# A change to a kernel

A Trainium2 kernel in raw Bass. Each change is traced through the code before it is run; then its result is given, and at the end why.

## The inputs

From the reference program:

~~~python
kernel_name = 'mk_adaln_ffn_d1_seqx_r2_eb3615'
_drawn_inputs = setup_inputs
def setup_inputs(seed: int=0):
    np.random.seed(seed)
    _w = jnp.asarray
    def _rec_inputs():
        import jax
        import jax.numpy as jnp
        _rk = jax.random.key(seed)
        x = -0.0003929 + 0.9999 * jax.random.normal(jax.random.fold_in(_rk, 1), (4, 1024, 512), jnp.float32)
        _lenS = 1024 - jax.random.randint(jax.random.fold_in(_rk, 7), (4,), 0, max(1, 1024 // 4) + 1, jnp.int32)
        _lenS2 = 1024 - jax.random.randint(jax.random.fold_in(_rk, 8), (4,), 0, max(1, 1024 // 4) + 1, jnp.int32)
        itok_B_0_63 = jax.random.randint(jax.random.fold_in(_rk, 11), (4,), 0, 64, jnp.int32)
        return (x, itok_B_0_63)
    x, itok_B_0_63 = _rec_inputs()
    def _L0_cond_setup():
        import jax, jax.numpy as jnp
        import numpy as np
        NUM_CATEGORIES = 64
        INPUT_DIM = 512
        HIDDEN_DIM = 512
        B = 128
        S = 64
        key = jax.random.key(seed)
        kx, kc, kw = jax.random.split(key, 3)
        x = jax.random.normal(kx, (B, S, INPUT_DIM), dtype=jnp.float32)
        cat_ids = jax.random.randint(kc, (B,), 0, NUM_CATEGORIES, dtype=jnp.int32)
        W = 0.02 * jax.random.normal(kw, (NUM_CATEGORIES, INPUT_DIM, HIDDEN_DIM), dtype=jnp.float32)
        b = jnp.zeros((NUM_CATEGORIES, HIDDEN_DIM), dtype=jnp.float32)
        return {'x': x, 'cat_ids': cat_ids, 'W': W, 'b': b}
    _L0_cond_all = _L0_cond_setup()
    _L0_cond_in = {k: v for k, v in _L0_cond_all.items() if k in ('W', 'b')}
    del _L0_cond_all
    def _L0_ffn_setup():
        import math
        import jax, jax.numpy as jnp
        import numpy as np
        B, S, D, F, E = (8, 1024, 512, 2048, 8)
        CAPACITY_FACTOR = 1.0
        key = jax.random.key(seed)
        k1, k2, k3, k4 = jax.random.split(key, 4)
        x = jax.random.normal(k1, (B, S, D), dtype=jnp.float32)
        Wr = jax.random.normal(k2, (D, E), dtype=jnp.float32) * (1.0 / math.sqrt(D))
        W1 = jax.random.normal(k3, (E, D, F), dtype=jnp.float32) * (1.0 / math.sqrt(D))
        W2 = jax.random.normal(k4, (E, F, D), dtype=jnp.float32) * (1.0 / math.sqrt(F))
        return {'x': x, 'Wr': Wr, 'W1': W1, 'W2': W2}
    _L0_ffn_all = _L0_ffn_setup()
    _L0_ffn_in = {k: v for k, v in _L0_ffn_all.items() if k in ('Wr', 'W1', 'W2')}
    del _L0_ffn_all
    return {'x': x, 'itok_B_0_63': itok_B_0_63, 'L0_cond_W': _L0_cond_in['W'], 'L0_cond_b': _L0_cond_in['b'], 'L0_ffn_Wr': _L0_ffn_in['Wr'], 'L0_ffn_W1': _L0_ffn_in['W1'], 'L0_ffn_W2': _L0_ffn_in['W2']}
def setup_inputs(seed=0):
    import zlib
    import numpy as np
    out = dict(_drawn_inputs(seed))
    spreads = {'L0_cond_b': (0.0, 0.1)}
    factors = {}
    for name, (base, spread) in spreads.items():
        noise = np.random.default_rng([zlib.crc32(name.encode()), seed]).standard_normal(out[name].shape)
        drawn = base * np.exp(spread * noise) if base else spread * noise
        out[name] = jnp.asarray(drawn.astype(out[name].dtype))
    for name, factor in factors.items():
        out[name] = (out[name] * factor).astype(out[name].dtype)
    return out
~~~

## The kernel

This version passes the check below.

~~~python
import concourse.bass as bass
from concourse import mybir
from contextlib import ExitStack
def moe_kernel(nc, x, x_t, cat, cond_w, cond_wt, cond_b, w_r, w_1, w_2, out, h_rows):
    f32, f32r = mybir.dt.float32, mybir.dt.float32r
    bf16, f16, u32 = mybir.dt.bfloat16, mybir.dt.float16, mybir.dt.uint32
    ALU = mybir.AluOpType
    ACTF = mybir.ActivationFunctionType
    AX = mybir.AxisListType
    P = 128
    TOKENS, D = x.shape
    E = w_r.shape[1]
    F = w_1.shape[2]
    CATS = cond_w.shape[0]
    BATCH = cat.shape[1]
    CAP = TOKENS // E
    DK = D // P
    CH = 512
    TPC = CH // P
    NCH = TOKENS // CH
    NT = TOKENS // P
    CPB = NCH // BATCH
    SB = CAP // P
    FT = F // P
    QF = CH // P
    QN = F // CH
    HI, LO = 0, 1
    ROUTE = [3, 5, 7, 9] + [TPC * (c - 1) for c in range(4, NCH)]
    CHOOSE = [n + 1 for n in ROUTE]
    PLACE = [n + 2 for n in ROUTE]
    FILL = [n + 4 for n in ROUTE]
    PRODUCT = [ROUTE[CPB * b] - (2 if b > 1 else 1) for b in range(BATCH)]
    SPLIT_X = [None, (1, 1, 2, 2), (4, 4, 5, 5), (6, 6, 7, 7)] + [range(TPC * (c - 2), TPC * (c - 1)) for c in range(4, NCH)]
    SPLIT_W = [None, (4, 5, 6, 6)] + [tuple(2 * TPC * (b - 1) + n for n in (1, 3, 3, 4)) for b in range(2, BATCH)]
    KEEP_FIRST, KEEP_GATHER, KEEP_BLOCK = 22, 20, 2
    SPLIT_W1 = [NT - 8, NT - 5]
    SPLIT_W2 = [NT - 4, NT - 2]
    Q = 6
    SKIP = 2 * TOKENS
    ctx = ExitStack()
    with ctx:
        def sb(name, shape, dt):
            return ctx.enter_context(nc.sbuf_tensor(name, shape, dt))
        def sem(name):
            return ctx.enter_context(nc.semaphore(name))
        stage = sb("stage", [P, 4, DK, CH], f32)
        w1s = sb("w1_split", [P, 2, 2, DK, CH], f32r)
        w2s = sb("w2_split", [P, 2, 2, DK, CH], f32r)
        xts = sb("xt_split", [P, 4, 2, DK, CH], f32r)
        hts = xts[:, 2, 0, :, :].rearrange("p (r s) c -> p r s c", r=2)
        rows = sb("rows", [P, 2, TPC, D], f32)
        b_rows = sb("b_rows", [P, BATCH, D], f32)
        select = sb("select", [P, 2, TPC, CAP], bf16)
        logits_t = sb("logits_t", [16, 2, CH], f32)
        ident = sb("ident", [P, P], f32)
        iota_c = sb("iota_c", [P, CAP], f16)
        before = sb("before", [P, P], bf16)
        ones = sb("ones", [P, P], bf16)
        wr16 = sb("wr16", [P, DK, 16], f32)
        b_col = sb("b_col", [P, BATCH, DK], f32)
        cat_sb = sb("cat_sb", [1, BATCH], mybir.dt.int32)
        m_split = sb("m_split", [P, DK, 16], f32r)
        bias16 = sb("bias16", [16, 2], f32)
        zeros = sb("zeros", [P, CH], bf16)
        first_e = sb("first_e", [P, TPC, E], f32)
        lg = sb("lg", [P, TPC, E], f32)
        top = sb("top", [P, TPC], f32)
        diff = sb("diff", [P, 2, TPC, E], f32)
        score = sb("score", [P, TPC, E], f32)
        best = sb("best", [P, TPC], f32)
        onehot = sb("onehot", [P, 2, TPC, E], bf16)
        count = sb("count", [P, 2, E], bf16)
        added = sb("added", [P, E], f32)
        expo = sb("expo", [P, 2, TPC, E], f32)
        total = sb("total", [P, TPC], f32)
        prob = sb("prob", [P, TPC], f32)
        rest = sb("rest", [P, TPC], f32)
        payload = sb("payload", [P, NT, Q], bf16)
        packed = sb("packed", [P, 2, TPC, E, Q], bf16)
        ranks = sb("ranks", [P, TPC, E], f32)
        rank = sb("rank", [P, TPC], f32)
        table = sb("table", [P, SB, E, Q], f32)
        tok_f = sb("tok_f", [P, E, SB], f32)
        hole = sb("hole", [P, E, SB], f32)
        tok_all = sb("tok_all", [P, E, SB], u32)
        put_all = sb("put_all", [P, E, SB], u32)
        p_low = sb("p_low", [P, E, SB], f32)
        p_all = sb("p_all", [P, E, SB], f32)
        p_cur = sb("p_cur", [P, SB], f32)
        y_ps = ctx.enter_context(nc.psum_tensor("y_ps", [P, SB, D], f32))
        acc_ps = ctx.enter_context(nc.psum_tensor("acc_ps", [P, 2, CH], f32))
        tp_ps = ctx.enter_context(nc.psum_tensor("tp_ps", [P, 2, CH], f32))
        cond_ps = [acc_ps[:, 0, :], acc_ps[:, 1, :], tp_ps[:, 1, :]]
        table_ps = y_ps[:, 0, 0:SB * E * Q].rearrange("p (s n) -> p s n", s=SB)
        tok_ps = y_ps[:, 1, 0:TPC * 16].rearrange("p (t s) -> p t s", t=TPC)
        rank_ps = y_ps[:, 2, 0:TPC * E]
        m_ps = y_ps[:, 3, 0:DK * E].rearrange("p (m e) -> p m e", m=DK)
        bias_ps = y_ps[0:16, 3, DK * E:DK * E + 1]
        s_cat = sem("cat_loaded")
        s_const = sem("small_loaded")
        s_wr0 = sem("wr_zeroed")
        s_brow = [sem(f"bias_rows{b}_loaded") for b in range(BATCH)]
        s_x0 = [sem(f"first_xt_block{k}") for k in range(DK)]
        s_w0 = [sem(f"first_cond_block{k}") for k in range(DK)]
        s_stage = [sem(f"stage{n}_full") for n in range(4)]
        s_mask = sem("masks_made")
        s_m = sem("m_product_done")
        s_msplit = sem("m_split_done")
        s_xhi = sem("xt_hi_done")
        s_xlo = sem("xt_lo_done")
        s_whi = sem("cond_hi_done")
        s_wlo = sem("cond_lo_done")
        s_lt = sem("logits_t_done")
        s_ltc = sem("logits_t_copied")
        s_lg = sem("logits_done")
        s_diff = sem("diff_done")
        s_exp = sem("exp_done")
        s_oh = sem("onehot_done")
        s_rank = sem("rank_done")
        s_sel = sem("select_done")
        s_tab = sem("table_step_done")
        s_dve = sem("vector_chain")
        s_acc = sem("acc_full")
        s_accf = sem("acc_free")
        s_hlast = sem("last_h_stored")
        s_hst = [sem(f"h_stored{n}") for n in range(2)]
        s_keep = sem("x_copied")
        s_idx = sem("tables_ready")
        s_hhi = sem("hidden_hi_done")
        s_w1hi = sem("w1_hi_done")
        s_w1lo = sem("w1_lo_done")
        s_w2hi = sem("w2_hi_done")
        s_w2lo = sem("w2_lo_done")
        s_tp = sem("xe_transposed")
        s_xehi = sem("xe_hi_done")
        s_xelo = sem("xe_lo_done")
        s_f2 = sem("outputs_full")
        s_pcur = sem("p_cur_done")
        s_y = sem("y_ps_read")
        s_hg = [sem(f"h_gathered{n}") for n in range(SB)]
        s_rows = sem("h_rows_here")
        s_xg = sem("x_gathered")
        s_put = sem("scattered")
        A_LOADS = [BATCH, BATCH - 1, BATCH - 1, BATCH]
        w1_v = w_1.rearrange("e (k p) f -> p e k f", p=P)
        w2_v = w_2.rearrange("e (q k p) d -> p (e q) k d", p=P, k=DK)
        xt_v = x_t.rearrange("(k p) n -> p k n", p=P)
        h_v = h_rows.rearrange("(c t p) d -> p c t d", p=P, t=TPC)
        block = ctx.enter_context(nc.Block())
        @block.sync
        def _(sp):
            def load_w1(e, q, slot):
                sp.dma_start(stage[:, slot, :, :],
                             w1_v[:, bass.ds(e, 1), :, q * CH:(q + 1) * CH].rearrange("p o k f -> p (o k) f")
                             ).then_inc(s_stage[slot], 16)
            def load_w2(n, slot):
                sp.dma_start(stage[:, 2 + slot, :, :],
                             w2_v[:, bass.ds(n, 1), :, :].rearrange("p o k d -> p (o k) d")
                             ).then_inc(s_stage[2 + slot], 16)
            sp.dma_start(cat_sb[0:1, :], cat).then_inc(s_cat, 16)
            sp.wait_ge(s_cat, 16)
            cats = [sp.value_load(cat_sb[0:1, b:b + 1], min_val=0, max_val=CATS - 1) for b in range(BATCH)]
            def cond_view(b):
                return cond_w[bass.ds(cats[b], 1), :, :].rearrange("o (k p) h -> p (o k) h", p=P)
            for k in range(DK):
                sp.dma_start(stage[:, 1, k, :], cond_view(0)[:, k, :]).then_inc(s_w0[k], 16)
            def load_cond_wt(b):
                sp.dma_start(stage[:, 0, :, :], cond_wt[bass.ds(cats[b], 1), :, :].rearrange(
                    "o (p k) d -> p (o k) d", p=P)).then_inc(s_stage[0], 16)
            def load_xt(c):
                sp.dma_start(stage[:, 2 + c % 2, :, :], xt_v[:, :, c * CH:(c + 1) * CH]
                             ).then_inc(s_stage[2 + c % 2], 16)
            def copy_x(b):
                n = TOKENS // BATCH
                sp.dma_start(out[b * n:(b + 1) * n, :], x[b * n:(b + 1) * n, :]).then_inc(s_keep, 16)
            load_xt(1)
            def load_bias_rows(b):
                sp.dma_start(b_rows[:, b, :], cond_b[bass.ds(cats[b], 1), :].to_broadcast([P, D])
                             ).then_inc(s_brow[b], 16)
            load_bias_rows(0)
            load_cond_wt(0)
            sp.wait_ge(s_wr0, 1)
            sp.dma_start(wr16[:, :, 0:E], w_r.rearrange("(p k) e -> p k e", p=P)).then_inc(s_const, 16)
            for b in range(BATCH):
                sp.dma_start(b_col[:, b, :], cond_b[bass.ds(cats[b], 1), :].rearrange("o (p k) -> p (o k)", p=P)
                             ).then_inc(s_const, 16)
            for b in range(1, BATCH):
                sp.wait_ge(s_xlo, DK * (CPB * b - 1))
                load_xt(CPB * b)
                sp.wait_ge(s_wlo, DK * b)
                sp.dma_start(stage[:, 1, :, :], cond_view(b)).then_inc(s_stage[1], 16)
                sp.wait_ge(s_m, b)
                load_cond_wt(b)
                sp.wait_ge(s_xlo, DK * CPB * b)
                load_xt(CPB * b + 1)
                load_bias_rows(b)
                copy_x(b)
            sp.wait_ge(s_m, BATCH)
            load_w1(0, 0, 0)
            sp.wait_ge(s_xlo, DK * (NCH - 1))
            load_w2(0, 0)
            sp.wait_ge(s_wlo, DK * BATCH)
            load_w1(0, 1, 1)
            sp.wait_ge(s_xlo, DK * NCH)
            load_w2(1, 1)
            copy_x(0)
            for t in range(TPC):
                sp.wait_ge(s_accf, TPC * (NCH - 1) + t + 1)
                sp.dma_start(h_v[:, NCH - 1, t, :], rows[:, (NCH - 1) % 2, t, :]).then_inc(s_hlast, 16)
            def load_later(e, q):
                later = q + 2
                sp.wait_ge(s_w1lo, e * (2 * QN) + 2 * (q + 1))
                load_w1(e + later // QN, later % QN, q % 2)
                sp.wait_ge(s_w2lo, e * (2 * QN) + 2 * (q + 1))
                load_w2(e * QN + later, q % 2)
            for s in range(SB):
                sp.wait_ge(s_hg[s], 16)
            with sp.Fori(0, E - 1) as e:
                for q in range(QN):
                    load_later(e, q)
            for q in range(QN - 2):
                load_later(E - 1, q)
            sp.wait_ge(s_w1lo, 2 * (E * QN - 1))
            sp.sem_inc(s_stage[0], 16)
            sp.wait_ge(s_w2lo, 2 * (E * QN - 1))
            sp.sem_inc(s_stage[2], 16)
        @block.gpsimd
        def _(pool):
            nc.gpsimd.memset(ones[:, :], 1.0).then_inc(s_mask, 1)
            nc.gpsimd.memset(zeros[:, :], 0.0).then_inc(s_mask, 1)
            nc.gpsimd.memset(wr16[:, :, :], 0.0).then_inc(s_wr0, 1)
            nc.gpsimd.memset(ident[:, :], 0.0).then_inc(s_mask, 1)
            nc.gpsimd.memset(before[:, :], 1.0).then_inc(s_mask, 1)
            nc.gpsimd.memset(payload[:, :, :], 1.0).then_inc(s_mask, 1)
            nc.gpsimd.memset(count[:, 0, :], 0.0).then_inc(s_mask, 1)
            pool.wait_ge(s_mask, 6)
            nc.gpsimd.affine_select(out=ident[:, :], in_=ident[:, :], compare_op=ALU.not_equal, fill=1.0,
                                    base=0, pattern=[[-1, P]], channel_multiplier=1).then_inc(s_mask, 1)
            nc.gpsimd.affine_select(out=before[:, :], in_=before[:, :], compare_op=ALU.is_gt, fill=0.0,
                                    base=0, pattern=[[1, P]], channel_multiplier=-1).then_inc(s_mask, 1)
            nc.gpsimd.iota(iota_c[:, :], pattern=[[1, CAP]], base=0, channel_multiplier=0,
                           allow_small_or_imprecise_dtypes=True).then_inc(s_mask, 1)
            nc.gpsimd.iota(first_e[:, :, :], pattern=[[0, TPC], [-1, E]], base=E, channel_multiplier=0,
                           allow_small_or_imprecise_dtypes=True).then_inc(s_mask, 1)
            nc.gpsimd.iota(payload[:, :, 0], pattern=[[1, NT]], base=0, channel_multiplier=0,
                           allow_small_or_imprecise_dtypes=True).then_inc(s_mask, 1)
            nc.gpsimd.iota(payload[:, :, 1], pattern=[[0, NT]], base=0, channel_multiplier=1,
                           allow_small_or_imprecise_dtypes=True).then_inc(s_mask, 1)
            for c in range(NCH - 1):
                pool.wait_ge(s_accf, TPC * (c + 1))
                pool.dma_start(h_v[:, c, :, :], rows[:, c % 2, :, :]).then_inc(s_hst[c % 2], 16)
            def gather(which, source, e, done):
                for s in range(SB):
                    pool.indirect_dma_start(
                        out=rows[:, which, s, :], out_offset=None, in_=source,
                        in_offset=bass.IndirectOffsetOnAxis(ap=tok_all[:, e, s:s + 1], axis=0),
                        bounds_check=TOKENS - 1, oob_is_err=False).then_inc(done[s], 16)
            pool.wait_ge(s_idx, 1)
            pool.wait_ge(s_hst[0], 16 * (NCH // 2))
            pool.wait_ge(s_hst[1], 16 * (NCH // 2 - 1))
            pool.wait_ge(s_hlast, 16 * TPC)
            gather(0, h_rows, 0, s_hg)
            gather(1, x, 0, [s_xg] * SB)
            pool.wait_ge(s_tp, DK)
            gather(0, h_rows, 1, s_hg)
            pool.wait_ge(s_keep, 16 * BATCH)
            for e in range(E):
                for s in range(SB):
                    pool.wait_ge(s_hg[s], 16 * min(e + 2, E))
                pool.sem_inc(s_rows, 1)
                if e + 2 < E:
                    pool.wait_ge(s_tp, DK * (e + 2))
                    gather(0, h_rows, e + 2, s_hg)
                for s in range(SB):
                    pool.wait_ge(s_y, SB * e + s + 2)
                    pool.indirect_dma_start(
                        out=out, out_offset=bass.IndirectOffsetOnAxis(ap=put_all[:, e, s:s + 1], axis=0),
                        in_=rows[:, 1, s, :], in_offset=None,
                        bounds_check=TOKENS - 1, oob_is_err=False).then_inc(s_put, 16)
                pool.wait_ge(s_put, 16 * SB * (e + 1))
                if e + 1 < E:
                    gather(1, x, e + 1, [s_xg] * SB)
        @block.scalar
        def _(act):
            def split_xt(c, k):
                if c == 0:
                    act.wait_ge(s_x0[k], 16)
                else:
                    slot = 2 + c % 2
                    act.wait_ge(s_stage[slot], 16 * ((c + 1) // 2))
                if c >= 4:
                    act.wait_ge(s_acc, TPC * (c - 3))
                nc.scalar.activation(xts[:, c % 4, HI, k, :], stage[:, 2 + c % 2, k, :], ACTF.Copy
                                     ).then_inc(s_xhi, 1)
            def split_cond(b, k):
                if b == 0:
                    act.wait_ge(s_w0[k], 16)
                else:
                    act.wait_ge(s_stage[1], 16 * b)
                if b >= 2:
                    act.wait_ge(s_acc, TPC * CPB * (b - 1))
                nc.scalar.activation(w2s[:, b % 2, HI, k, :], stage[:, 1, k, :], ACTF.Copy
                                     ).then_inc(s_whi, 1)
            def copy_logits(c):
                act.wait_ge(s_msplit, c // CPB + 1)
                act.wait_ge(s_lt, c + 1)
                if c >= 2:
                    act.wait_ge(s_lg, c - 1)
                nc.scalar.activation(logits_t[:, c % 2, :], tp_ps[0:16, 0, :], ACTF.Identity,
                                     bias=bias16[:, (c // CPB) % 2:(c // CPB) % 2 + 1]).then_inc(s_ltc, 1)
            def exps(c):
                act.wait_ge(s_diff, c + 1)
                nc.scalar.activation(expo[:, c % 2, :, :], diff[:, c % 2, :, :], ACTF.Exp).then_inc(s_exp, 1)
            def split_w1(half, stage_count, slot):
                act.wait_ge(s_stage[slot], stage_count)
                ks = slice(2 * half, 2 * half + 2)
                nc.scalar.activation(w1s[:, slot, HI, ks, :], stage[:, slot, ks, :], ACTF.Copy
                                     ).then_inc(s_w1hi, 1)
            def split_w2(half, stage_count, slot):
                act.wait_ge(s_stage[2 + slot], stage_count)
                ks = slice(2 * half, 2 * half + 2)
                nc.scalar.activation(w2s[:, slot, HI, ks, :], stage[:, 2 + slot, ks, :], ACTF.Copy
                                     ).then_inc(s_w2hi, 1)
            for k in range(DK):
                act.dma_start(stage[:, 2, k, :], xt_v[:, k, 0:CH]).then_inc(s_x0[k], 16)
            for k in range(DK):
                split_xt(0, k)
            for k in range(DK):
                split_cond(0, k)
            for n in range(NT):
                for c in range(1, NCH):
                    for k in range(DK):
                        if SPLIT_X[c][k] == n:
                            split_xt(c, k)
                for b in range(1, BATCH):
                    for k in range(DK):
                        if SPLIT_W[b][k] == n:
                            split_cond(b, k)
                if n in ROUTE:
                    copy_logits(ROUTE.index(n))
                if n in CHOOSE:
                    exps(CHOOSE.index(n))
                if n in SPLIT_W1:
                    split_w1(SPLIT_W1.index(n), 16 * (A_LOADS[0] + 1), 0)
                if n in SPLIT_W2:
                    split_w2(SPLIT_W2.index(n), 16 * (A_LOADS[2] + 1), 0)
            def split_xe(n, par, k, bank):
                act.wait_ge(s_tp, n + 1)
                nc.scalar.activation(xts[:, par, HI, k, :], bank, ACTF.Copy).then_inc(s_xehi, 1)
            for k in range(DK):
                split_xe(k, 0, k, y_ps[:, k, :])
            with act.Fori(0, E // 2) as pair:
                for par in range(2):
                    for j in range(FT):
                        q, m = j // QF, j % QF
                        tile = pair * (2 * FT) + par * FT + j
                        act.wait_ge(s_acc, NT + 1 + tile)
                        nc.scalar.activation(hts[:, j % 2, HI, :], acc_ps[:, j % 2, :], ACTF.Relu
                                             ).then_inc(s_hhi, 1)
                        slot = (q + 1) % 2
                        full = pair * (16 * QN) + 16 * ((par * QN + q + 1) // 2 + 1)
                        if m < 2:
                            split_w1(m, full + 16 * A_LOADS[slot], slot)
                        else:
                            split_w2(m - 2, full + 16 * A_LOADS[2 + slot], slot)
                        if FT // 2 - 2 <= j < FT // 2 - 2 + DK:
                            k = j - (FT // 2 - 2)
                            split_xe(pair * (2 * DK) + (par + 1) * DK + k, 1 - par, k, tp_ps[:, k % 2, :])
        @block.vector
        def _(dve):
            chained = [0]
            def then(ins):
                chained[0] += 1
                ins.then_inc(s_dve, 1)
                dve.wait_ge(s_dve, chained[0])
            def split_xt(c, k):
                dve.wait_ge(s_xhi, DK * c + k + 1)
                nc.vector.tensor_tensor(xts[:, c % 4, LO, k, :], stage[:, 2 + c % 2, k, :],
                                        xts[:, c % 4, HI, k, :].bitcast(f32), ALU.subtract).then_inc(s_xlo, 1)
            def split_cond(b, k):
                dve.wait_ge(s_whi, DK * b + k + 1)
                nc.vector.tensor_tensor(w2s[:, b % 2, LO, k, :], stage[:, 1, k, :],
                                        w2s[:, b % 2, HI, k, :].bitcast(f32), ALU.subtract).then_inc(s_wlo, 1)
            def split_m(b):
                dve.wait_ge(s_m, b + 1)
                then(nc.vector.tensor_copy(m_split[:, :, 0:E], m_ps))
                nc.vector.tensor_tensor(m_split[:, :, E:2 * E], m_ps, m_split[:, :, 0:E].bitcast(f32),
                                        ALU.subtract)
                if b >= 2:
                    dve.wait_ge(s_ltc, CPB * (b - 1))
                nc.vector.tensor_copy(bias16[:, b % 2:b % 2 + 1], bias_ps).then_inc(s_msplit, 1)
            def store_h(c, t):
                n = TPC * c + t
                if t == 0 and c >= 2:
                    dve.wait_ge(s_hst[c % 2], 16 * (c // 2))
                dve.wait_ge(s_acc, n + 1)
                if n % (TPC * CPB) == 0:
                    dve.wait_ge(s_brow[c // CPB], 16)
                nc.vector.tensor_tensor(rows[:, c % 2, t, :], cond_ps[n % 3], b_rows[:, c // CPB, :],
                                        ALU.add).then_inc(s_accf, 1)
            def wide(v):
                return v.unsqueeze(2).to_broadcast([P, TPC, E])
            def choose(c):
                par = c % 2
                dve.wait_ge(s_lg, c + 1)
                then(nc.vector.tensor_reduce(lg[:, :, :], tok_ps.rearrange("p t (s e) -> p t e s", s=2),
                                             AX.X, ALU.add))
                then(nc.vector.tensor_reduce(top[:, :], lg[:, :, :], AX.X, ALU.max))
                if c >= 2:
                    dve.wait_ge(s_exp, c - 1)
                chained[0] += 1
                nc.vector.tensor_tensor(diff[:, par, :, :], lg[:, :, :], wide(top[:, :]), ALU.subtract
                                        ).then_inc(s_diff, 1)
                chained[0] -= 1
                dve.wait_ge(s_diff, c + 1)
                then(nc.vector.scalar_tensor_tensor(score[:, :, :], diff[:, par, :, :], 0.0, first_e[:, :, :],
                                                    ALU.is_equal, ALU.mult))
                then(nc.vector.tensor_reduce(best[:, :], score[:, :, :], AX.X, ALU.max))
                then(nc.vector.tensor_tensor(onehot[:, par, :, :], score[:, :, :], wide(best[:, :]), ALU.is_equal))
                then(nc.vector.tensor_reduce(added[:, :], onehot[:, par, :, :].rearrange("p t e -> p e t"),
                                             AX.X, ALU.add))
                nc.vector.tensor_tensor(count[:, 1 - par, :], count[:, par, :], added[:, :], ALU.add
                                        ).then_inc(s_oh, 1)
            def place(c):
                par = c % 2
                tiles = slice(TPC * c, TPC * (c + 1))
                dve.wait_ge(s_exp, c + 1)
                then(nc.vector.tensor_reduce(total[:, :], expo[:, par, :, :], AX.X, ALU.add))
                then(nc.vector.reciprocal(prob[:, :], total[:, :]))
                then(nc.vector.tensor_copy(payload[:, tiles, 3], prob[:, :]))
                then(nc.vector.tensor_tensor(rest[:, :], prob[:, :], payload[:, tiles, 3], ALU.subtract))
                then(nc.vector.tensor_copy(payload[:, tiles, 4], rest[:, :]))
                then(nc.vector.tensor_tensor(payload[:, tiles, 5], rest[:, :], payload[:, tiles, 4], ALU.subtract))
                if c >= 2:
                    dve.wait_ge(s_tab, c - 1)
                nc.vector.tensor_tensor(packed[:, par, :, :, :],
                                        onehot[:, par, :, :].unsqueeze(3).to_broadcast([P, TPC, E, Q]),
                                        payload[:, tiles, :].unsqueeze(2).to_broadcast([P, TPC, E, Q]),
                                        ALU.mult)
                dve.wait_ge(s_rank, c + 1)
                then(nc.vector.tensor_tensor(ranks[:, :, :], rank_ps.rearrange("p (t e) -> p t e", t=TPC),
                                             onehot[:, par, :, :], ALU.mult))
                then(nc.vector.tensor_reduce(rank[:, :], ranks[:, :, :], AX.X, ALU.add))
                for t in range(TPC):
                    last = nc.vector.tensor_scalar(select[:, par, t, :], iota_c[:, :], rank[:, t:t + 1], None,
                                                   ALU.is_equal)
                last.then_inc(s_sel, 1)
            def split_w1(half, count, slot):
                dve.wait_ge(s_w1hi, count)
                ks = slice(2 * half, 2 * half + 2)
                nc.vector.tensor_tensor(w1s[:, slot, LO, ks, :], stage[:, slot, ks, :],
                                        w1s[:, slot, HI, ks, :].bitcast(f32), ALU.subtract).then_inc(s_w1lo, 1)
            def split_w2(half, count, slot):
                dve.wait_ge(s_w2hi, count)
                ks = slice(2 * half, 2 * half + 2)
                nc.vector.tensor_tensor(w2s[:, slot, LO, ks, :], stage[:, 2 + slot, ks, :],
                                        w2s[:, slot, HI, ks, :].bitcast(f32), ALU.subtract).then_inc(s_w2lo, 1)
            def make_tables():
                by_e = "p s e -> p e s"
                dve.wait_ge(s_tab, NCH)
                then(nc.vector.tensor_copy(table[:, :, :, :].rearrange("p s e q -> p s (e q)"),
                                           table_ps))
                then(nc.vector.scalar_tensor_tensor(tok_f[:, :, :], table[:, :, :, 0].rearrange(by_e), float(P),
                                                    table[:, :, :, 1].rearrange(by_e), ALU.mult, ALU.add))
                then(nc.vector.tensor_copy(tok_all[:, :, :], tok_f[:, :, :]))
                then(nc.vector.tensor_scalar(hole[:, :, :], table[:, :, :, 2].rearrange(by_e), -float(SKIP),
                                             float(SKIP), ALU.mult, ALU.add))
                then(nc.vector.tensor_tensor(put_all[:, :, :], tok_f[:, :, :], hole[:, :, :], ALU.add))
                then(nc.vector.tensor_tensor(p_low[:, :, :], table[:, :, :, 4].rearrange(by_e),
                                             table[:, :, :, 5].rearrange(by_e), ALU.add))
                nc.vector.tensor_tensor(p_all[:, :, :], table[:, :, :, 3].rearrange(by_e), p_low[:, :, :],
                                        ALU.add).then_inc(s_idx, 1)
            for k in range(DK):
                split_xt(0, k)
            for k in range(DK):
                split_cond(0, k)
            for n in range(NT):
                store_h(n // TPC, n % TPC)
                if n == 0:
                    dve.wait_ge(s_mask, 12)
                for c in range(1, NCH):
                    for k in range(DK):
                        if SPLIT_X[c][k] == n:
                            split_xt(c, k)
                for b in range(1, BATCH):
                    for k in range(DK):
                        if SPLIT_W[b][k] == n:
                            split_cond(b, k)
                if n in CHOOSE:
                    choose(CHOOSE.index(n))
                if n in PLACE:
                    place(PLACE.index(n))
                if n in PRODUCT:
                    split_m(PRODUCT.index(n))
                if n in SPLIT_W1:
                    split_w1(SPLIT_W1.index(n), SPLIT_W1.index(n) + 1, 0)
                if n in SPLIT_W2:
                    split_w2(SPLIT_W2.index(n), SPLIT_W2.index(n) + 1, 0)
                if n == FILL[-1] + 1:
                    make_tables()
            def split_xe(n, par, k, bank):
                dve.wait_ge(s_xehi, n + 1)
                nc.vector.tensor_tensor(xts[:, par, LO, k, :], bank,
                                        xts[:, par, HI, k, :].bitcast(f32), ALU.subtract).then_inc(s_xelo, 1)
            for k in range(DK):
                split_xe(k, 0, k, y_ps[:, k, :])
            dve.wait_ge(s_idx, 1)
            dve.sem_inc(s_y, 1)
            with dve.Fori(0, E // 2) as pair:
                for par in range(2):
                    e = pair * 2 + par
                    for j in range(FT):
                        q, m = j // QF, j % QF
                        tile = pair * (2 * FT) + par * FT + j
                        dve.wait_ge(s_hhi, tile + 1)
                        nc.vector.scalar_tensor_tensor(hts[:, j % 2, LO, :], acc_ps[:, j % 2, :], 0.0,
                                                       hts[:, j % 2, HI, :].bitcast(f32), ALU.max, ALU.subtract
                                                       ).then_inc(s_accf, 1)
                        slot = (q + 1) % 2
                        halves = pair * (4 * QN) + 2 * (par * QN + q + 1)
                        if m < 2:
                            split_w1(m, halves + m + 1, slot)
                        else:
                            split_w2(m - 2, halves + m - 1, slot)
                        if FT // 2 - 2 <= j < FT // 2 - 2 + DK:
                            k = j - (FT // 2 - 2)
                            split_xe(pair * (2 * DK) + (par + 1) * DK + k, 1 - par, k, tp_ps[:, k % 2, :])
                    dve.wait_ge(s_y, e * SB + 1)
                    nc.vector.tensor_copy(p_cur[:, :], p_all[:, bass.ds(e, 1), :].rearrange("p o s -> p (o s)")
                                          ).then_inc(s_pcur, 1)
                    dve.wait_ge(s_pcur, e + 1)
                    dve.wait_ge(s_xg, e * 64 + 64)
                    for s in range(SB):
                        dve.wait_ge(s_f2, e * SB + s + 1)
                        nc.vector.scalar_tensor_tensor(rows[:, 1, s, :], y_ps[:, s, :], p_cur[:, s:s + 1],
                                                       rows[:, 1, s, :], ALU.mult, ALU.add).then_inc(s_y, 1)
        @block.tensor
        def _(pe):
            PARTS = ((HI, HI), (HI, LO), (LO, HI))
            def m_product(b):
                pe.wait_ge(s_stage[0], 16 * (b + 1))
                if b == 0:
                    pe.wait_ge(s_const, 16 * (BATCH + 1))
                else:
                    pe.wait_ge(s_msplit, b)
                for m in range(DK):
                    for k in range(DK):
                        nc.tensor.matmul(m_ps[:, m, :], stage[:, 0, k, m * P:(m + 1) * P], wr16[:, k, 0:E],
                                         start=(k == 0), stop=(k == DK - 1))
                for k in range(DK):
                    last = nc.tensor.matmul(bias_ps, wr16[:, k, :], b_col[:, b, k:k + 1],
                                            start=(k == 0), stop=(k == DK - 1))
                last.then_inc(s_m, 1)
            def route(c):
                pe.wait_ge(s_msplit, c // CPB + 1)
                pe.wait_ge(s_xlo, DK * (c + 1))
                if c >= 1:
                    pe.wait_ge(s_ltc, c)
                for k in range(DK):
                    for part in (HI, LO):
                        last = nc.tensor.matmul(tp_ps[0:16, 0, :], m_split[:, k, :], xts[:, c % 4, part, k, :],
                                                start=(k == 0 and part == HI), stop=(k == DK - 1 and part == LO))
                last.then_inc(s_lt, 1)
            def by_token(c):
                pe.wait_ge(s_ltc, c + 1)
                if c >= 1:
                    pe.wait_ge(s_oh, c)
                for t in range(TPC):
                    last = nc.tensor.transpose(tok_ps[:, t, :], logits_t[:, c % 2, t * P:(t + 1) * P],
                                               ident[0:16, 0:16])
                last.then_inc(s_lg, 1)
            def rank_of(c):
                pe.wait_ge(s_oh, c + 1)
                if c >= 1:
                    pe.wait_ge(s_sel, c)
                nc.tensor.matmul(rank_ps, before[:, :], onehot[:, c % 2, :, :].rearrange("p t e -> p (t e)"),
                                 start=True, stop=False)
                for t in range(TPC - 1):
                    later = TPC - 1 - t
                    nc.tensor.matmul(rank_ps[:, (t + 1) * E:], ones[:, :],
                                     onehot[:, c % 2, t:t + 1, :].to_broadcast([P, later, E]),
                                     start=False, stop=False)
                nc.tensor.matmul(rank_ps, ones[:, :],
                                 count[:, c % 2, :].unsqueeze(1).to_broadcast([P, TPC, E]),
                                 start=False, stop=True).then_inc(s_rank, 1)
            def fill_table(c):
                pe.wait_ge(s_sel, c + 1)
                for t in range(TPC):
                    for s in range(SB):
                        last = nc.tensor.matmul(table_ps[:, s, :], select[:, c % 2, t, s * P:(s + 1) * P],
                                                packed[:, c % 2, t, :, :].rearrange("p e q -> p (e q)"),
                                                start=False, stop=(c, t, s) == (NCH - 1, TPC - 1, SB - 1))
                last.then_inc(s_tab, 1)
            def open_table():
                nc.tensor.matmul(table_ps.rearrange("p s n -> p (s n)"), ones[:, :], zeros[:, 0:SB * E * Q],
                                 start=True, stop=False)
            def cond_tile(c, t):
                n = TPC * c + t
                if t == 0 and n > 0:
                    pe.wait_ge(s_xlo, DK * (c + 1))
                    pe.wait_ge(s_wlo, DK * (c // CPB + 1))
                if n >= 3:
                    pe.wait_ge(s_accf, n - 2)
                for k in range(DK):
                    if n == 0:
                        pe.wait_ge(s_wlo, k + 1)
                    for a, w in PARTS:
                        last = nc.tensor.matmul(cond_ps[n % 3], xts[:, c % 4, a, k, t * P:(t + 1) * P],
                                                w2s[:, (c // CPB) % 2, w, k, :],
                                                start=(k == 0 and (a, w) == (HI, HI)),
                                                stop=(k == DK - 1 and (a, w) == (LO, HI)))
                last.then_inc(s_acc, 1)
            def keep_warm(times):
                for _ in range(times):
                    nc.tensor.matmul(acc_ps[:, 1, :], ones[:, :], zeros[:, :], start=True, stop=True)
            pe.wait_ge(s_mask, 2)
            keep_warm(KEEP_FIRST)
            for n in range(NT):
                cond_tile(n // TPC, n % TPC)
                if n == 0:
                    pe.wait_ge(s_mask, 12)
                    open_table()
                if n in FILL:
                    fill_table(FILL.index(n))
                if n in PRODUCT:
                    m_product(PRODUCT.index(n))
                if n in ROUTE:
                    route(ROUTE.index(n))
                if n in CHOOSE:
                    by_token(CHOOSE.index(n))
                if n in PLACE:
                    rank_of(PLACE.index(n))
            def transpose_block(bank, s, k):
                return nc.tensor.transpose(bank[:, s * P:(s + 1) * P], rows[:, 0, s, k * P:(k + 1) * P], ident[:, :])
            pe.wait_ge(s_accf, NT)
            keep_warm(KEEP_GATHER)
            for s in range(SB):
                pe.wait_ge(s_hg[s], 16)
                for k in range(DK):
                    last = transpose_block(y_ps[:, k, :], s, k)
                    if s == SB - 1:
                        last.then_inc(s_tp, 1)
                if s < SB - 1:
                    keep_warm(KEEP_BLOCK)
            with pe.Fori(0, E // 2) as pair:
                for par in range(2):
                    def second(j):
                        slot, kk = (j // QF) % 2, j % QF
                        tile = pair * (2 * FT) + par * FT + j
                        if kk == 0:
                            pe.wait_ge(s_w2lo, pair * (4 * QN) + 2 * (par * QN + j // QF + 1))
                        if j == 0:
                            pe.wait_ge(s_y, pair * (2 * SB) + par * SB + 1)
                        pe.wait_ge(s_accf, NT + 1 + tile)
                        for s in range(SB):
                            for a, w in PARTS:
                                last = nc.tensor.matmul(y_ps[:, s, :], hts[:, j % 2, a, s * P:(s + 1) * P],
                                                        w2s[:, slot, w, kk, :],
                                                        start=(j == 0 and (a, w) == (HI, HI)),
                                                        stop=(j == FT - 1 and (a, w) == (LO, HI)))
                            if j == FT - 1:
                                last.then_inc(s_f2, 1)
                    for j in range(FT):
                        slot, jj = (j // QF) % 2, j % QF
                        tile = pair * (2 * FT) + par * FT + j
                        if jj == 0:
                            pe.wait_ge(s_w1lo, pair * (4 * QN) + 2 * (par * QN + j // QF + 1))
                        pe.wait_ge(s_accf, NT - 1 + tile)
                        for k in range(DK):
                            if j == 0:
                                pe.wait_ge(s_xelo, pair * (2 * DK) + par * DK + k + 1)
                            for w, a in PARTS:
                                last = nc.tensor.matmul(acc_ps[:, j % 2, :], w1s[:, slot, w, k, jj * P:(jj + 1) * P],
                                                        xts[:, par, a, k, :],
                                                        start=(k == 0 and (w, a) == (HI, HI)),
                                                        stop=(k == DK - 1 and (w, a) == (LO, HI)))
                        last.then_inc(s_acc, 1)
                        if FT // 2 - 2 <= j < FT // 2 - 2 + DK:
                            k = j - (FT // 2 - 2)
                            if k == 0:
                                pe.wait_ge(s_rows, pair * 2 + par + 1)
                            pe.wait_ge(s_xelo, pair * (2 * DK) + (par + 1) * DK + k - 1)
                            for s in range(SB):
                                last = transpose_block(tp_ps[:, k % 2, :], s, k)
                            last.then_inc(s_tp, 1)
                        if j >= 1:
                            second(j - 1)
                    second(FT - 1)
def kernel(**inputs):
    import numpy as np
    import concourse.bacc as bacc
    from concourse.bass_utils import run_bass_kernel_spmd
    x = np.ascontiguousarray(inputs["x"])
    batch, seq, width = x.shape
    x = x.reshape(batch * seq, width)
    arrays = {
        "x": x,
        "x_t": np.ascontiguousarray(x.T),
        "cat": np.ascontiguousarray(inputs["itok_B_0_63"]).reshape(1, batch),
        "cond_w": np.ascontiguousarray(inputs["L0_cond_W"]),
        "cond_wt": np.ascontiguousarray(np.transpose(inputs["L0_cond_W"], (0, 2, 1))),
        "cond_b": np.ascontiguousarray(inputs["L0_cond_b"]),
        "w_r": np.ascontiguousarray(inputs["L0_ffn_Wr"]),
        "w_1": np.ascontiguousarray(inputs["L0_ffn_W1"]),
        "w_2": np.ascontiguousarray(inputs["L0_ffn_W2"]),
    }
    nc = bacc.Bacc("TRN2", target_bir_lowering=False, num_devices=1)
    args = [nc.dram_tensor(n, a.shape, mybir.dt.from_np(a.dtype), kind="ExternalInput").ap()
            for n, a in arrays.items()]
    out = nc.dram_tensor("out", x.shape, mybir.dt.float32, kind="ExternalOutput").ap()
    h_rows = nc.dram_tensor("h_rows", x.shape, mybir.dt.float32).ap()
    moe_kernel(nc, *args, out, h_rows)
    r = run_bass_kernel_spmd(nc, [arrays], core_ids=[0])
    return r.results[0]["out"].reshape(batch, seq, width)
~~~

## The check

Each version is built for the chip and then run in the instruction-level simulator with its race detector on. The run must end, and the outputs must be finite and agree with the reference within bounds. A version can fail by a data race, a semaphore race, a deadlock, NaN or inf, wrong values, a read of memory that it has not written, or a refusal by the build. The simulator fills memory that was never written with NaN and refuses most reads of bytes that still belong to an earlier tile. The race detector takes semaphore waits and drains, with what follows from them, as order. Queue order serves between TensorE's matmuls and transposes, except in the row-tile case below; on another engine it does not order a compute instruction's write after an earlier compute instruction's read, whatever the distance. It also counts as data races, when nothing orders them, two engines on one PSUM bank and 32-partition quadrant, reads included; two matmuls from different row tiles of one tiling mode into one bank and quadrant; and two Pool instructions in which different Q7 cores both read or both write the same 16 partitions, the cores being counted from each operand's start partition. A wait on an engine's compute instruction covers its earlier compute instructions. Most reads of SBUF or PSUM bytes last written under another tensor's name are refused, padding included.

## Change 1, to the kernel above

~~~diff
--- before.py
+++ after.py
@@ -37,6 +37,9 @@
     SPLIT_W2 = [NT - 4, NT - 2]
     Q = 6
     SKIP = 2 * TOKENS
+    G = 32
+    NG = CAP // G
+    NQ = P // G
     ctx = ExitStack()
     with ctx:
         def sb(name, shape, dt):
@@ -85,6 +88,9 @@
         tok_all = sb("tok_all", [P, E, SB], u32)
         put_all = sb("put_all", [P, E, SB], u32)
         p_low = sb("p_low", [P, E, SB], f32)
+        part = sb("part", [P, 1], f32)
+        spread_w = sb("spread_w", [P, NQ, NQ, G], f32)
+        idx_all = sb("idx_all", [P, E, NG], u32)
         p_all = sb("p_all", [P, E, SB], f32)
         p_cur = sb("p_cur", [P, SB], f32)
         y_ps = ctx.enter_context(nc.psum_tensor("y_ps", [P, SB, D], f32))
@@ -94,6 +100,7 @@
         table_ps = y_ps[:, 0, 0:SB * E * Q].rearrange("p (s n) -> p s n", s=SB)
         tok_ps = y_ps[:, 1, 0:TPC * 16].rearrange("p (t s) -> p t s", t=TPC)
         rank_ps = y_ps[:, 2, 0:TPC * E]
+        idx_ps = y_ps[:, 1, 0:NQ * E * SB].rearrange("p (q e s) -> p q e s", q=NQ, e=E)
         m_ps = y_ps[:, 3, 0:DK * E].rearrange("p (m e) -> p m e", m=DK)
         bias_ps = y_ps[0:16, 3, DK * E:DK * E + 1]
         s_cat = sem("cat_loaded")
@@ -126,6 +133,9 @@
         s_hst = [sem(f"h_stored{n}") for n in range(2)]
         s_keep = sem("x_copied")
         s_idx = sem("tables_ready")
+        s_spread = sem("slots_spread")
+        s_quart = sem("quarter_tables_ready")
+        s_hq = sem("h_quarters_gathered")
         s_hhi = sem("hidden_hi_done")
         s_w1hi = sem("w1_hi_done")
         s_w1lo = sem("w1_lo_done")
@@ -145,6 +155,8 @@
         w1_v = w_1.rearrange("e (k p) f -> p e k f", p=P)
         w2_v = w_2.rearrange("e (q k p) d -> p (e q) k d", p=P, k=DK)
         xt_v = x_t.rearrange("(k p) n -> p k n", p=P)
+        h_parts = h_rows.rearrange("n (a d) -> (n a) d", a=NQ)
+        h_quart = rows[:, 0, :, :].rearrange("p t d -> p (t d)")
         h_v = h_rows.rearrange("(c t p) d -> p c t d", p=P, t=TPC)
         block = ctx.enter_context(nc.Block())
         @block.sync
@@ -246,6 +258,9 @@
                            allow_small_or_imprecise_dtypes=True).then_inc(s_mask, 1)
             nc.gpsimd.iota(payload[:, :, 1], pattern=[[0, NT]], base=0, channel_multiplier=1,
                            allow_small_or_imprecise_dtypes=True).then_inc(s_mask, 1)
+            pool.wait_ge(s_mask, 12)
+            nc.gpsimd.tensor_copy(spread_w[:, :, :, :], ident[:, :].rearrange("p (q g) -> p q g", q=NQ)
+                                  .unsqueeze(2).to_broadcast([P, NQ, NQ, G])).then_inc(s_mask, 1)
             for c in range(NCH - 1):
                 pool.wait_ge(s_accf, TPC * (c + 1))
                 pool.dma_start(h_v[:, c, :, :], rows[:, c % 2, :, :]).then_inc(s_hst[c % 2], 16)
@@ -255,6 +270,12 @@
                         out=rows[:, which, s, :], out_offset=None, in_=source,
                         in_offset=bass.IndirectOffsetOnAxis(ap=tok_all[:, e, s:s + 1], axis=0),
                         bounds_check=TOKENS - 1, oob_is_err=False).then_inc(done[s], 16)
+            def gather_quarters(e):
+                for t in range(NG):
+                    pool.indirect_dma_start(
+                        out=h_quart[:, t * P:(t + 1) * P], out_offset=None, in_=h_parts,
+                        in_offset=bass.IndirectOffsetOnAxis(ap=idx_all[:, e, t:t + 1], axis=0),
+                        bounds_check=NQ * TOKENS - 1, oob_is_err=False).then_inc(s_hq, 16)
             pool.wait_ge(s_idx, 1)
             pool.wait_ge(s_hst[0], 16 * (NCH // 2))
             pool.wait_ge(s_hst[1], 16 * (NCH // 2 - 1))
@@ -262,15 +283,15 @@
             gather(0, h_rows, 0, s_hg)
             gather(1, x, 0, [s_xg] * SB)
             pool.wait_ge(s_tp, DK)
-            gather(0, h_rows, 1, s_hg)
+            pool.wait_ge(s_quart, 1)
+            gather_quarters(1)
             pool.wait_ge(s_keep, 16 * BATCH)
             for e in range(E):
-                for s in range(SB):
-                    pool.wait_ge(s_hg[s], 16 * min(e + 2, E))
+                pool.wait_ge(s_hq, 16 * NG * min(e + 1, E - 1))
                 pool.sem_inc(s_rows, 1)
                 if e + 2 < E:
                     pool.wait_ge(s_tp, DK * (e + 2))
-                    gather(0, h_rows, e + 2, s_hg)
+                    gather_quarters(e + 2)
                 for s in range(SB):
                     pool.wait_ge(s_y, SB * e + s + 2)
                     pool.indirect_dma_start(
@@ -396,7 +417,9 @@
                 dve.wait_ge(s_acc, n + 1)
                 if n % (TPC * CPB) == 0:
                     dve.wait_ge(s_brow[c // CPB], 16)
-                nc.vector.tensor_tensor(rows[:, c % 2, t, :], cond_ps[n % 3], b_rows[:, c // CPB, :],
+                nc.vector.tensor_tensor(rows[:, c % 2, t, :].rearrange("p (r b) -> p b r", b=DK),
+                                        cond_ps[n % 3].rearrange("p (b r) -> p b r", b=DK),
+                                        b_rows[:, c // CPB, :].rearrange("p (b r) -> p b r", b=DK),
                                         ALU.add).then_inc(s_accf, 1)
             def wide(v):
                 return v.unsqueeze(2).to_broadcast([P, TPC, E])
@@ -470,6 +493,9 @@
                                              table[:, :, :, 5].rearrange(by_e), ALU.add))
                 nc.vector.tensor_tensor(p_all[:, :, :], table[:, :, :, 3].rearrange(by_e), p_low[:, :, :],
                                         ALU.add).then_inc(s_idx, 1)
+            for a in range(NQ):
+                last = nc.vector.memset(part[a * G:(a + 1) * G, :], float(a))
+            then(last)
             for k in range(DK):
                 split_xt(0, k)
             for k in range(DK):
@@ -477,7 +503,7 @@
             for n in range(NT):
                 store_h(n // TPC, n % TPC)
                 if n == 0:
-                    dve.wait_ge(s_mask, 12)
+                    dve.wait_ge(s_mask, 13)
                 for c in range(1, NCH):
                     for k in range(DK):
                         if SPLIT_X[c][k] == n:
@@ -502,10 +528,17 @@
                 dve.wait_ge(s_xehi, n + 1)
                 nc.vector.tensor_tensor(xts[:, par, LO, k, :], bank,
                                         xts[:, par, HI, k, :].bitcast(f32), ALU.subtract).then_inc(s_xelo, 1)
+            dve.wait_ge(s_spread, 1)
+            nc.vector.tensor_scalar(idx_all[:, :, :].rearrange("p e (s q) -> p q e s", q=NQ), idx_ps, float(NQ),
+                                    part[:, 0:1], ALU.mult, ALU.add).then_inc(s_quart, 1)
             for k in range(DK):
                 split_xe(k, 0, k, y_ps[:, k, :])
             dve.wait_ge(s_idx, 1)
             dve.sem_inc(s_y, 1)
+            h_blocks = h_quart.rearrange("p (t j b) -> p b t j", b=DK, j=G)
+            def transpose_chunk(k):
+                nc.vector.transpose(tp_ps[:, k % 2, :].rearrange("p (t j) -> p t j", j=G), h_blocks[:, k, :, :]
+                                    ).then_inc(s_tp, 1)
             with dve.Fori(0, E // 2) as pair:
                 for par in range(2):
                     e = pair * 2 + par
@@ -524,6 +557,9 @@
                             split_w2(m - 2, halves + m - 1, slot)
                         if FT // 2 - 2 <= j < FT // 2 - 2 + DK:
                             k = j - (FT // 2 - 2)
+                            if k == 0:
+                                dve.wait_ge(s_rows, pair * 2 + par + 1)
+                            transpose_chunk(k)
                             split_xe(pair * (2 * DK) + (par + 1) * DK + k, 1 - par, k, tp_ps[:, k % 2, :])
                     dve.wait_ge(s_y, e * SB + 1)
                     nc.vector.tensor_copy(p_cur[:, :], p_all[:, bass.ds(e, 1), :].rearrange("p o s -> p (o s)")
@@ -618,7 +654,7 @@
             for n in range(NT):
                 cond_tile(n // TPC, n % TPC)
                 if n == 0:
-                    pe.wait_ge(s_mask, 12)
+                    pe.wait_ge(s_mask, 13)
                     open_table()
                 if n in FILL:
                     fill_table(FILL.index(n))
@@ -631,9 +667,19 @@
                 if n in PLACE:
                     rank_of(PLACE.index(n))
             def transpose_block(bank, s, k):
-                return nc.tensor.transpose(bank[:, s * P:(s + 1) * P], rows[:, 0, s, k * P:(k + 1) * P], ident[:, :])
+                return nc.tensor.transpose(bank[:, s * P:(s + 1) * P], rows[:, 0, s, :].rearrange(
+                    "p (r b) -> p b r", b=DK)[:, k, :], ident[:, :])
+            def spread(q):
+                return nc.tensor.matmul(idx_ps[:, q, :, :].rearrange("p e s -> p (e s)"),
+                                        spread_w[:, q, :, :].rearrange("p a g -> p (a g)"),
+                                        tok_f[:, :, :].rearrange("p e s -> p (e s)"), start=True, stop=True)
+            pe.wait_ge(s_idx, 1)
+            for q in range(NQ):
+                last = spread(q)
+            last.then_inc(s_spread, 1)
             pe.wait_ge(s_accf, NT)
             keep_warm(KEEP_GATHER)
+            pe.wait_ge(s_quart, 1)
             for s in range(SB):
                 pe.wait_ge(s_hg[s], 16)
                 for k in range(DK):
@@ -675,14 +721,6 @@
                                                         start=(k == 0 and (w, a) == (HI, HI)),
                                                         stop=(k == DK - 1 and (w, a) == (LO, HI)))
                         last.then_inc(s_acc, 1)
-                        if FT // 2 - 2 <= j < FT // 2 - 2 + DK:
-                            k = j - (FT // 2 - 2)
-                            if k == 0:
-                                pe.wait_ge(s_rows, pair * 2 + par + 1)
-                            pe.wait_ge(s_xelo, pair * (2 * DK) + (par + 1) * DK + k - 1)
-                            for s in range(SB):
-                                last = transpose_block(tp_ps[:, k % 2, :], s, k)
-                            last.then_inc(s_tp, 1)
                         if j >= 1:
                             second(j - 1)
                     second(FT - 1)
~~~

### Trace

1. Hunks in order, with D=512, E=8, DK=4, TPC=SB=4, NT=32, FT=16.
 - Constants G=32, NG=16, NQ=4.
 - New SBUF tensors `part`, `spread_w`, `idx_all`; new PSUM view `idx_ps` (y_ps bank 1, columns 0..127).
 - Semaphores `s_spread`, `s_quart`, `s_hq`; views `h_parts` (16384 x 128) and `h_quart` ([P, 2048] over `rows[:, 0]`).
 - Pool: a `spread_w` copy takes s_mask to 13; `gather_quarters` replaces the h gathers for experts 1..7.
 - Vector: `store_h` permutes columns; `part` memsets; `idx_all`; `transpose_chunk` increments s_tp.
 - PE: s_mask wait 13, strided `transpose_block`, `spread`, an s_quart wait; the in-loop transposes go, with their s_rows and s_xelo waits.

2. Space. Old total per partition: stage, w1s and w2s 98304; xts 65536; rows 16384; b_rows and select 16384; logits_t 4096; sum 200704. The small tensors add about 7688, giving 208392. New: part 4, spread_w 2048, idx_all 512, so 210956. The usable space is about 208 KiB (224-16), leaving about 1,900 bytes. Rounding some ten 16-byte tensors up to 32 costs under 200. It fits, with a narrow margin.

3. s_mask. Six memsets, two affine_selects and four iotas make 12. `pool.wait_ge(s_mask, 12)` precedes the copy, so `ident` is finished; the copy makes 13. `ident` viewed p q g, unsqueezed at 2, broadcasts to [P,4,4,32], four dimensions, all SBUF. PE passes 13 at n=0, long before `spread`. All increments come from Pool.

4. `store_h`. Output "p (r b) -> p b r" with b=4 puts column b*128+r at position 4r+b; both inputs use "(b r) -> b r" and have shape [P,4,128]. The h stores copy whole rows, so DRAM rows are permuted the same way. Expert 0's `transpose_block` picks "(r b) -> b r"[:, k, :], which recovers columns k*128+r. That matches w1's "(k p)". Correct.

5. Is the index right? `spread_w[p', q, a, g]` = ident[p', 32q+g], so the output at partition 32a+g is tok_f[32q+g, e, s]. Times 4 plus part (a) gives row token*4+a of `h_parts`. `idx_all` is written through "(s q)", so t = 4s+q, and slot s*128+32q+g = 32t+g. Part a holds positions 128a..128a+127, meaning r = 32a..32a+31 with b = 0..3. The maximum index is 4095*4+3 = 16383, equal to the bound. The integers are small and one product per sum is nonzero, so fp32 is exact. Unfilled slots give token 0, still within bounds.

6. Order around `idx_ps`. PE waits s_idx, whose vector instruction follows every `choose` read of tok_ps in bank 1 (the last at n=25). `tok_f` is complete by then. Each q starts and stops in its own 32 columns, so clearing the bank's bits harms nothing. Vector waits s_spread before reading; PE waits s_quart before `transpose_block` overwrites bank 1. `part` is written in four 32-partition memsets, and `then(last)` waits. The order make_tables, spread, idx_all contains no cycle: PE's cond loop needs nothing from the late vector code.

7. Gathers. `gather_quarters(1)` follows s_tp >= 4 (PE finished reading rows[0], after waiting for its gathers) and s_quart. It issues 16 DMAs of +16 = 256. Pool at e=0 waits 256, at e=3 1024, at e=7 1792 = 7*256. At every wait all issued DMAs are included, since the next batch is issued afterward. The 16 destinations are disjoint column ranges. The h_rows stores were waited for through s_hst and s_hlast. s_hg now ends at 16 each; its remaining waits ask 16.

8. Block transpose content. `h_blocks[:, k]` is [P, t=16, j=32], element offset t*128+4j+k. Partition 32a+g holds slot 32t+g, column k*128+32a+j. Swapping each 32x32 block gives partition 32a+j, column 32t+g. That is feature k*128+partition, slot = column, as xts needs. VectorE transposes 32x32 blocks, and the Trainium skill's PSUM page lets it write PSUM with 4-byte dtypes; the output is fp32. The transpose table names only SBUF as its destination, so a builder restriction is not fully excluded.

9. Can s_tp, now incremented by two engines, be met by the wrong one? PE makes 1..4. Vector's first is after s_rows >= 1, which Pool gives after waiting s_tp >= 4. Thus the sources are ordered. Vector makes 8 during expert 0 and 4(e+2) during expert e, as Pool asks before overwriting rows[0]; ACT's n+1 also agrees.

10. tp_ps reuse, the riskiest. Queue order does not protect a vector write after a vector read. At k=2 (j=8) transpose writes bank 0, read by vector `split_xe` k=0 at j=6. Does s_hhi close it? PE's tile 8 waits only for tile 6's vector result, which precedes that read, so no. But `split_xe` k=1 waits s_xehi; ACT gave it after s_tp from transpose k=1; that vector instruction follows `split_xe` k=0. A wait on it covers the earlier read, so k=2 is ordered. Likewise k=3 after the k=1 read through transpose k=2. The next expert's k=0 and k=1 come after transpose k=3 and later vector results waited through PE and ACT. ACT's read of bank k%2 is done at the same s_xehi wait. The vector read after its own transpose is ordered by the same chain.

11. First use of tp_ps: bank 0 was read by ACT in `copy_logits`, bank 1 by `store_h`; PE's wait s_accf >= 32 and then s_acc and s_hhi order both before pair 0's j=6.

12. Waits removed with the PE block. Does ACT's write of xts[1-par] still follow PE's reads of it in the previous expert? ACT at j=6 has waited s_acc NT+1+tile, and those matmuls come later on PE. Vector's LO write follows s_xehi. PE no longer touches tp_ps or rows[0] in the loop, so its s_rows and s_xelo waits protected nothing else.

13. Deadlock. Vector at expert e, j=6 waits s_rows e+1. Pool reaches it after s_y up to 4e+1, given at the end of expert e-1, and after its puts. Pool then waits s_tp from vector's four transposes, each advanced by ACT. At e=7 Pool increments without a new gather, and vector transposes stale but finite rows whose result is unused. The last trip ends.

14. Weighing: numbers, counts and orders all close. The riskiest new access is the vector write of tp_ps over its own earlier read, closed by `dve.wait_ge(s_xehi, n + 1)` of the preceding chunk. The remaining doubts are the builder's treatment of a strided fp32 transpose into PSUM and the narrow space margin. The forecast is a pass.

Verdict before the run: it passes the check (chance of passing: 80 in 100).

### Result

The version passed the check. It also gave the right result on a Trainium2 chip.

## Why change 1 passed

A near version failed with a data race:

~~~text
RaceCondition: Serialization hazard (Pool instruction with Q7 core 2 writing SBUF partitions 32-47 then Pool instruction with Q7 core 0 writing SBUF partitions 32-47): the earlier instruction is Pool instruction #11 and engine Pool is only synchronized with Pool instructions through #4 when the current instruction issues; two Q7 cores both reading, or both writing, the same 16 SBUF partitions at the same time can corrupt data and hang the Pool engine (seen on trn2 hardware). Make the Pool engine wait for the earlier instruction's completion before it issues the current one.
Earlier instruction:
[cut]
~~~

From that version to this one:

~~~diff
--- before.py
+++ after.py
@@ -246,6 +246,4 @@
             nc.gpsimd.memset(payload[:, :, :], 1.0).then_inc(s_mask, 1)
             nc.gpsimd.memset(count[:, 0, :], 0.0).then_inc(s_mask, 1)
-            for a in range(NQ):
-                nc.gpsimd.memset(part[a * G:(a + 1) * G, :], float(a)).then_inc(s_mask, 1)
             pool.wait_ge(s_mask, 6)
             nc.gpsimd.affine_select(out=ident[:, :], in_=ident[:, :], compare_op=ALU.not_equal, fill=1.0,
@@ -261,5 +259,5 @@
             nc.gpsimd.iota(payload[:, :, 1], pattern=[[0, NT]], base=0, channel_multiplier=1,
                            allow_small_or_imprecise_dtypes=True).then_inc(s_mask, 1)
-            pool.wait_ge(s_mask, 12 + NQ)
+            pool.wait_ge(s_mask, 12)
             nc.gpsimd.tensor_copy(spread_w[:, :, :, :], ident[:, :].rearrange("p (q g) -> p q g", q=NQ)
                                   .unsqueeze(2).to_broadcast([P, NQ, NQ, G])).then_inc(s_mask, 1)
@@ -290,7 +288,6 @@
             pool.wait_ge(s_keep, 16 * BATCH)
             for e in range(E):
-                if e + 1 < E:
-                    pool.wait_ge(s_hq, 16 * NG * (e + 1))
-                    pool.sem_inc(s_rows, 1)
+                pool.wait_ge(s_hq, 16 * NG * min(e + 1, E - 1))
+                pool.sem_inc(s_rows, 1)
                 if e + 2 < E:
                     pool.wait_ge(s_tp, DK * (e + 2))
@@ -497,4 +494,7 @@
                 nc.vector.tensor_tensor(p_all[:, :, :], table[:, :, :, 3].rearrange(by_e), p_low[:, :, :],
                                         ALU.add).then_inc(s_idx, 1)
+            for a in range(NQ):
+                last = nc.vector.memset(part[a * G:(a + 1) * G, :], float(a))
+            then(last)
             for k in range(DK):
                 split_xt(0, k)
@@ -504,5 +504,5 @@
                 store_h(n // TPC, n % TPC)
                 if n == 0:
-                    dve.wait_ge(s_mask, 13 + NQ)
+                    dve.wait_ge(s_mask, 13)
                 for c in range(1, NCH):
                     for k in range(DK):
@@ -655,5 +655,5 @@
                 cond_tile(n // TPC, n % TPC)
                 if n == 0:
-                    pe.wait_ge(s_mask, 13 + NQ)
+                    pe.wait_ge(s_mask, 13)
                     open_table()
                 if n in FILL:
~~~

For the printed race, the deciding place is where `part` is filled. Its slices `part[a * G:(a + 1) * G, :]` start at partitions 0, 32, 64 and 96. The passing version writes them with `nc.vector.memset`, and `then(last)` waits before anything reads them, so no Q7 core takes part.

The near version used `nc.gpsimd.memset` right after the full-width Pool memsets, with no wait before `pool.wait_ge(s_mask, 6)`. In a Pool compute instruction the cores count from the operand's start partition. In `part[32:64]` core 0 therefore writes partitions 32-47, which core 2 writes in a full-width memset. The message states this rule: two cores both writing the same 16 partitions must be separated by a completion wait. Pool was synchronized only through #4 when the current instruction issued. The printed part of the message does not name the pair. The later one is the `part` memset for a = 1, the only Pool compute operand that starts at partition 32; the earlier one is a full-width Pool memset.

The one Pool compute instruction that the change adds, the `spread_w` copy, starts at partition 0 and follows `pool.wait_ge(s_mask, 12)`. The reuse of `tp_ps` is ordered by `dve.wait_ge(s_xehi, n + 1)` of the preceding chunk.

The trace in hindsight. The forecast was right. Step 10 decided it: the k=1 transpose follows the k=0 read on Vector, and the `s_xehi` wait for k=1 orders that read before the k=2 write of bank 0. One remark in step 10 is false, without effect on the verdict: `s_hhi` at j=8 would close the hazard too, because ACT's Relu of that tile follows ACT's `split_xe` for k=1, which waited for that transpose's `s_tp`. Recounted: 210956 bytes leave about 1,900; `s_mask` ends at 13; `s_hq` reaches 1792; the largest index is 16383. Step 6 has the `part` memsets on Vector but does not say why the engine matters; the Pool core rule is never tested. The pass settles the two doubts left in step 14: the build accepts the strided fp32 Vector transpose into PSUM, and the space suffices. The correct chip run supports the transpose there as well.

To carry over. When small memsets at start partitions such as 32, 64 or 96 are added, check the engine: on Pool the cores count from that start, so a wait is needed after a Pool instruction in which other cores write the same 16 partitions.
